# A change to a kernel

A Trainium2 kernel in raw Bass. Each change is traced through the code before it is run; then its result is given, and at the end why.

## The inputs

From the reference program:

~~~python
kernel_name = 'mk_adj_resnorm_d2_adj_r2_fa58e3'
~~~

The reference program's inputs, by name, type and shape:

~~~text
x: float32 [128, 128, 128]
adj: float32 [128, 128]
L0_gnn_Wg0: float32 [128, 128]
L0_gnn_bg0: float32 [128]
L0_gnn_Wg1: float32 [128, 128]
L0_gnn_bg1: float32 [128]
L0_gnn_Wih: float32 [4, 512, 128]
L0_gnn_Whh: float32 [4, 512, 128]
L0_gnn_bih: float32 [4, 512]
L0_gnn_bhh: float32 [4, 512]
L1_gnn_W1: float32 [256, 128]
L1_gnn_b1: float32 [256]
L1_gnn_g1: float32 [256]
L1_gnn_be1: float32 [256]
L1_gnn_W2: float32 [128, 256]
L1_gnn_b2: float32 [128]
L1_gnn_g2: float32 [128]
L1_gnn_be2: float32 [128]
~~~

## The kernel

This version passes the check below. Parts that the changes do not touch are left out, as marked.

~~~python
import math
from contextlib import ExitStack
import numpy as np
import concourse.bass as bass
from concourse import mybir
F32 = mybir.dt.float32
F16 = mybir.dt.float16
F32R = mybir.dt.float32r
ALU = mybir.AluOpType
ACT = mybir.ActivationFunctionType
P = 128
BANK = 512
EPS = 1e-5
GB = 8
SKIPS = (2, 3, 4)
W_SCALE = 2.0 ** 6
A_SCALE = 2.0 ** 4
H_SCALE = 2.0 ** 14
GATES_FIRST = ("i", "g", "o")
GATES_NEXT = ("i", "g", "f", "o")
GATE_AT = {"i": 0, "f": 1, "g": 2, "o": 3}
LSTM_JOBS = [("lstm", 1, c) for c in range(2)] + [("lstm", p, k) for p in SKIPS for k in range(p)]
def gates_of(job):
    return GATES_FIRST if job[1] == 1 or job[2] == 0 else GATES_NEXT
def columns_of(job):
    return BANK if job[1] == 1 else GB * (P // job[1])
def matmul_us(columns, passes):
    return passes * (columns / 2.4 + 2.5) / 1e3
ROUNDED_US = 0.235
MIX_US = 2 * matmul_us(2 * P + 7, 1)
WIDE_US = 2 * matmul_us(2 * BANK, 1)
def vector_us(columns, rate=1):
    return (77 + columns / rate) / 960 - 0.01
def scalar_us(columns, pointers):
    return (51 + 93 * pointers + columns / 1.2) / 1e3
FRONT_PAIRED = 3
BACK_WIDE = 2
LAST_APART = True
def front_stage(paired=False):
    ops, bank_free = [], None
    for stage, parts, before in (("mix0", 4, None), ("lin0", 1, "mix0"), ("lin1", 4, "lin0"), ("mix1", 4, "lin1")):
# ... lines 42 to 57 left out
BANK_OF = {"i": 0, "g": 1, "f": 2, "o": 0}
def bank_of(job, gate):
    return 2 if gate == "o" and gates_of(job) == GATES_FIRST else BANK_OF[gate]
def bank_reader(job, gate):
    return [n for n in gates_of(job) if bank_of(job, n) == BANK_OF[gate]][-1]
# ... lines 63 to 121 left out
        after = ("back", "mixed_low", min(n, 1)) if wide else ("back", "z_stats", n - 1) if n else ("back", "mixed_low", 1)
# ... lines 123 to 141 left out
def count_signals():
    total, at = {}, {}
    for _, op, _, _ in front_stage() + lstm_stage() + back_stage():
        name = signal_of(op)
        if name:
            total[name] = total.get(name, 0) + 1
            at[op] = total[name]
    return total, at
EARLIER = {
# ... lines 151 to 160 left out
SIGNAL_US = {"PE": {"ACT": 0.21, "DVE": 0.2, "PE": 4.0}, "ACT": {"PE": 0.29, "DVE": 0.16},
             "DVE": {"PE": 0.18, "DVE": 0.13, "ACT": 0.13, "POOL": 0.16}, "POOL": {"DVE": 0.2}}
AHEAD = {("DVE", "odd"): 0.1, ("DVE", "even"): 0.1, ("DVE", "front"): 0.3, ("DVE", "back"): -0.15,
         ("ACT", "back"): 0.4}
AHEAD_KIND = {("ACT", "mix0", "out"): 0.75, ("ACT", "lin0", "out"): -0.05, ("ACT", "lstm", 3): 0.05,
              ("ACT", "back", "z_stored"): -0.15, ("DVE", "back", "residual"): 0.1, ("DVE", "back", "stats"): 0.05}
AHEAD_LAST = {("back", 3): 0.15, ("front", 1): 0.1, ("back", 1): -0.2, ("front", 0): -0.05, ("odd", 0): -0.05}
AHEAD_OP = {
# ... lines 169 to 280 left out
def ahead(engine, stream, op, from_last):
    kind = op[0][0:2] if isinstance(op[0], tuple) else op[0:2]
    return (AHEAD_OP.get((engine, stream, op), 0) + AHEAD.get((engine, stream), 0) + AHEAD_KIND.get((engine, *kind), 0)
            + AHEAD_LAST.get((stream, from_last), 0))
# ... lines 285 to 293 left out
    at = dict.fromkeys(queue, 0)
# ... lines 295 to 319 left out
def cut_order(halves):
    order = plan_order(halves)
    cuts = [t for t, q, op in order["PE"] if op == ("mix0", "product", 0, 0) and q % 2 == 0]
    chunks = {e: [[(q - 2 * k, op) for t, q, op in ops
                   if (k == 0 or t >= cuts[k]) and (k + 1 == len(cuts) or t < cuts[k + 1])]
                  for k in range(len(cuts))] for e, ops in order.items()}
    runs = [(k0, k1) for k0 in range(1, len(cuts)) for k1 in range(k0 + 1, len(cuts))
            if all(c[k] == c[k0] for c in chunks.values() for k in range(k0, k1))
            and all(q + 2 * k0 >= by for c in chunks.values() for q, op in c[k0] for by, _ in EARLIER.get(op, ()))]
    return chunks, max(runs, key=lambda r: r[1] - r[0])
def gnn_lstm_kernel(nc, x, adj, adjT, w0, b0_rep, w1, b1_rep, wih1, b_ih, b_hh, wr, gw1, gw2, vec1, vec2, out):
    HALVES = x.shape[0]
    GROUPS = HALVES // 2
    HW = GB * P
    CHUNKS = HALVES * 2
    PER, AT = count_signals()
    CHUNK_OF, (LOOP_FROM, LOOP_TO) = cut_order(HALVES)
    x1_dram = nc.dram_tensor("x1_kept", [HALVES, P, HW], F32, kind="Internal").ap()
    with ExitStack() as ctx:
        def sb(name, shape, dt=F32):
            return ctx.enter_context(nc.sbuf_tensor(name, shape, dt))
        def sem(name):
            return ctx.enter_context(nc.semaphore(name))
# ... lines 343 to 345 left out
        ident = sb("ident", [P, P])
# ... lines 347 to 362 left out
        small = sb("small", [P, 16])
# ... lines 364 to 366 left out
        x_front = sb("x_front", [P, 2, BANK])
        mixed = sb("mixed", [P, 2, BANK])
        h0T_at = nc.sbuf_base
        h0T = sb("h0T", [P, 2, BANK])
        h1_lo = nc.alloc_sbuf_tensor_at("h1_lo", [P, 2, BANK], F32R, offset=h0T_at)
        h1_hi = sb("h1_hi", [P, 2, BANK], F32R)
        def two(name, shape, dt=F32):
            return [sb(f"{name}{h}", shape, dt) for h in range(2)]
        h_hi = two("h_hi", [P, P, GB], F16)
        h_lo = two("h_lo", [P, P, GB], F16)
        s_hi = two("s_hi", [P, BANK], F16)
        s_lo = two("s_lo", [P, BANK], F16)
        acts = {n: two(f"gate_{n}", [P, BANK]) for n in "igfo"}
        cell = two("cell", [P, BANK])
        rows_sb = sb("rows_sb", [P, 2, BANK])
        normed_sb = sb("normed_sb", [P, 2, BANK])
        rows = rows_sb
        normed = normed_sb
        scaled = [mixed, h0T, x_front, rows_sb]
        shapes = (("bn", (GB, 6)), ("comb", (3, GB)), ("veps", (GB,)), ("rstd", (GB,)), ("mean_rstd", (GB,)))
        terms = {name: [sb(name, [P, *shape])[:]] for name, shape in shapes}
        for u in range(1, 4):
            at = 96 * (u - 1)
            for name, shape in shapes:
                size = math.prod(shape)
                t = acts["i"][0][:, at:at + size]
                terms[name].append(t.rearrange("p (a n) -> p a n", a=shape[0]) if len(shape) > 1 else t)
                at += size
        bn, comb, veps, rstd, mean_rstd = (terms[name] for name, _ in shapes)
# ... lines 396 to 399 left out
        gate_bank = [[ctx.enter_context(nc.psum_tensor(f"gate_bank{h}{n}", [P, BANK], F32)) for n in range(3)]
                     for h in range(2)]
        front_bank = ctx.enter_context(nc.psum_tensor("front_bank", [P, BANK], F32))
        back_bank = ctx.enter_context(nc.psum_tensor("back_bank", [P, BANK], F32))
        setup_bank = gate_bank[1][2]
        row_bank = [gate_bank[0][0:2], gate_bank[1][0:2], [gate_bank[0][2], gate_bank[1][2]],
                    [front_bank, back_bank]]
# ... lines 407 to 425 left out
        S = {name: [sem(f"{name}{h}") for h in range(2)] if name in lstm_signals else sem(name) for name in PER}
# ... lines 427 to 441 left out
        r_ready = sem("r_ready")
        r_split = sem("r_split")
        r_high = sem("r_high")
        w2_ready = sem("w2_ready")
        z2_full = [sem(f"z2_full{m}") for m in range(4)]
        z2_kept = [sem(f"z2_kept{m}") for m in range(4)]
        z2_early = sem("early_z2_moments")
        sem_bn2 = sem("bn2_step")
        sem_bn2_pow = sem("bn2_pow")
        y_scaled = [[sem(f"y_scaled{n}{u}") for u in range(4)] for n in range(2)]
        x1_back = sem("x1_back")
        x1_back_end = sem("x1_back_end")
        bn2_mean = sem("bn2_mean")
        y_full = [sem(f"y_full{u}") for u in range(4)]
        y_mom = [sem(f"y_moments{u}") for u in range(4)]
        y_rstd = [sem(f"y_rstd{u}") for u in range(4)]
        y_norm = [sem(f"y_normed{u}") for u in range(4)]
        y_last = sem("y_last_normed")
        y_here = sem("y_normed_by_vector")
        y_out = sem("y_stored")
        y_shift = [sem(f"y_shift{u}") for u in range(4)]
        def signal(ins, op, h):
            name = signal_of(op)
            ins.then_inc(S[name][h] if name in lstm_signals else S[name], 1)
        def wait(eng, op, g, h):
            name = signal_of(op)
            if name in lstm_signals:
                eng.wait_ge(S[name][h], g * PER[name] + AT[op])
            else:
                eng.wait_ge(S[name], g * (2 * PER[name]) + (h * PER[name] + AT[op]))
        def wait_earlier(eng, op, g, h, by):
            h_then = (h - by) % 2
            g_then = g + (h - by) // 2 if (h - by) // 2 else g
            if not (isinstance(g_then, int) and g_then < 0):
                wait(eng, op, g_then, h_then)
        def loads(g, h, extra=0):
            return g * 32 + (16 * h + 16 + extra)
        def run(eng, engine, emit):
            def chunk(k, at):
                for q, op in CHUNK_OF[engine][at]:
                    emit(op, k + q // 2 if q // 2 else k, q % 2)
            for k in range(LOOP_FROM):
                chunk(k, k)
            with eng.Fori(LOOP_FROM, LOOP_TO) as k:
                chunk(k, LOOP_FROM)
            for k in range(LOOP_TO, len(CHUNK_OF[engine])):
                chunk(k, k)
        def paired(g, h):
            return isinstance(g, int) and 2 * g + h < FRONT_PAIRED
        def wide(g, h):
            return isinstance(g, int) and 2 * g + h >= HALVES - BACK_WIDE
        def agg(n):
            both = rows[:, n, :].bitcast(F16)
            return both[:, 0:BANK], both[:, BANK:2 * BANK]
        def front_to(g, h, n):
            return back_bank if paired(g, h) and n == 1 else front_bank
        def back_to(g, h, n):
            return gate_bank[0][n - 1] if wide(g, h) and n else back_bank
# ... lines 500 to 502 left out
        TURN = 8
        FIRST_SPLIT, SPLIT = (7,), (2, 6, 7)
        FIRST_RELUS, RELU_ORDER = (0, 1, 2, 3, 4, 7, 5, 6), (2, 0, 1, 6, 3, 4, 7, 5)
        def split_parts(c, k, j):
            return 2 * k + j + 1 if isinstance(c, int) and c == 0 else (
                c * (2 * len(SPLIT)) + (2 * k + j + 1 - 2 * (len(SPLIT) - len(FIRST_SPLIT))))
        def turn_order(c):
            return (FIRST_SPLIT, FIRST_RELUS) if isinstance(c, int) and c == 0 else (SPLIT, RELU_ORDER)
        w2_hi, w2_lo = (acts["g"][0][:].bitcast(F16)[:, 2 * P * n:2 * P * (n + 1)].rearrange("p (j n) -> p j n", j=2)
                        for n in range(2))
        r_parts = [t[:].bitcast(F16) for t in (x_front, mixed, rows_sb)]
        z2_bank = [gate_bank[0][0], gate_bank[1][0], gate_bank[0][2], gate_bank[1][2]]
        LAST = HALVES // 4 - 1
        free_at_start = [z2_kept, y_full, y_norm]
        FIRST_LOADS, LOADS = 4, 8
        STAY_WARM = 20
        WARM_UP = 8
        block = ctx.enter_context(nc.Block())
        def scale_z2(eng, n, t, u):
            eng.wait_ge(y_full[u], 2 * t + 1)
            eng.tensor_scalar(scaled[u][:, n, :],
                              z[:, bass.ds(8 * t + (2 * u + n), 1), 0, :].rearrange("p o n -> p (o n)"),
                              small[:, 1:2], small[:, 2:3], ALU.mult, ALU.add).then_inc(y_scaled[n][u], 1)
        def flat(t):
            return t.rearrange("p a n -> p (a n)")
        def last_z_bank(n):
            return last_bank[(0, 2, 1, 3)[n]]
        def half_of(dram, g, h):
            if isinstance(g, int):
                return dram[2 * g + h]
            return dram[bass.ds(2 * g + h, 1)].rearrange("o p n -> p (o n)")
        def x1_at(g, h):
            return z[:, bass.ds(4 * g + 2 * h, 2), 1, :]
        @block.sync
        def _(sp):
            sp.dma_start(x_front[:, 0, :], x[0][:, 0:BANK]).then_inc(sem_x_first, 16)
            sp.dma_start(x_front[:, 1, :], x[0][:, BANK:2 * BANK]).then_inc(sem_x, 16)
            for dst, src in ((adj_sb[:], adj), (w0_sb[:], w0), (bias0[:], b0_rep),
                             (w1_sb[:], w1)):
# ... lines 542 to 547 left out
            def next_front(g, h):
                wait(sp, ("mix0", "product", 1, 3), g, h)
                g_next, h_next = (g, 1) if h == 0 else (g + 1, 0)
                sp.dma_start(flat(x_front[:]), half_of(x, g_next, h_next)).then_inc(sem_x, 16)
            def back(g, h, more=True):
                wait(sp, ("back", "normed", 1), g, h)
                sp.dma_start(half_of(x1_dram, g, h), flat(normed[:])).then_inc(sem_kept, 16)
                if more:
                    wait(sp, ("back", "z", 3), g, h)
                    g_next, h_next = (g, 1) if h == 0 else (g + 1, 0)
                    sp.dma_start(flat(rows[:]), half_of(x, g_next, h_next)).then_inc(sem_xb, 16)
# ... lines 559 to 570 left out
            sp.wait_ge(last_normed, 2)
            sp.dma_start(x1_dram[HALVES - 1], flat(normed[:])).then_inc(sem_kept, 16)
            sp.wait_ge(sem_kept, 16 * HALVES)
            def fetch_x1(g, h, signal):
                for c in range(2):
                    sp.wait_ge(z2_full[2 * h + c], g + 1)
                sp.dma_start(x1_at(g, h), half_of(x1_dram, g, h).rearrange("p (a n) -> p a n", a=2)
                             ).then_inc(signal, 16)
# ... lines 579 to 583 left out
            def store(t, u):
                g, h = 2 * t + u // 2, u % 2
                sp.wait_ge(y_norm[u], t + 2)
                sp.dma_start(half_of(out, g, h).rearrange("p (a n) -> p a n", a=2), x1_at(g, h)).then_inc(y_out, 16)
            with sp.Fori(0, LAST) as t:
# ... lines 589 to 594 left out
            for n in range(2):
                if n == 0:
                    sp.wait_ge(y_last, 1)
                else:
                    sp.wait_ge(y_here, 2)
                sp.dma_start(out[HALVES - 1][:, n * BANK:(n + 1) * BANK], z[:, CHUNKS - 2 + n, 1, :]
                             ).then_inc(y_out, 16)
            sp.wait_ge(y_out, 16 * (HALVES + 1))
        @block.gpsimd
        def _(pool):
            for pair in free_at_start:
                for s in pair:
                    pool.sem_inc(s, 1)
            nc.gpsimd.memset(ident[:], 0.0).then_inc(sem_ident, 1)
            nc.gpsimd.memset(neg_half[:], -0.5).then_inc(sem_ident, 1)
            pool.wait_ge(sem_ident, 2)
            nc.gpsimd.affine_select(out=ident[:], in_=ident[:], compare_op=ALU.not_equal, fill=1.0, base=0,
                                    pattern=[[-1, P]], channel_multiplier=1).then_inc(sem_ident, 1)
            pool.wait_ge(sem_degree, 4)
            nc.gpsimd.tensor_tensor(small[:, 3:4], small[:, 2:3], neg_half[:, 0:1], ALU.pow).then_inc(sem_setup_pool, 1)
            def emit(op, g, h):
                wait(pool, ("back", "moments", 2), g, h)
                signal(nc.gpsimd.tensor_tensor(rstd[0][:], veps[0][:], neg_half[:], ALU.pow), op, h)
            run(pool, "POOL", emit)
            for n in range(2):
                at = slice(4 * n, 4 * n + 4)
                pool.wait_ge(last_moments, 4 * n + 4)
                nc.gpsimd.tensor_tensor(rstd[0][:, at], veps[0][:, at], neg_half[:, at], ALU.pow).then_inc(last_rstd, 1)
            pool.wait_ge(sem_bn1, 2)
            nc.gpsimd.tensor_tensor(small[:, 6:8], small[:, 4:6], neg_half[:, 0:2], ALU.pow).then_inc(sem_bn1_pow, 1)
            for c in range(CHUNKS // TURN):
                split, relus = turn_order(c)
                for k, m in enumerate(split):
                    parts = r_parts[SPLIT.index(m)]
                    pool.wait_ge(r_ready, c * (2 * TURN) + (2 * relus.index(m) + 2))
                    if c > 1 or (c and m in FIRST_SPLIT):
                        pool.wait_ge(z2_full[m % 4], (c - 1) * (TURN // 4) + (m // 4 + 1))
                    for j in range(2):
                        nc.gpsimd.tensor_copy(parts[:, j, 0:BANK], z[:, c * TURN + m, j, :]).then_inc(r_high, 1)
                    for j in range(2):
                        pool.wait_ge(r_high, split_parts(c, k, j))
                        nc.gpsimd.tensor_tensor(parts[:, j, BANK:2 * BANK], z[:, c * TURN + m, j, :],
                                                parts[:, j, 0:BANK], ALU.subtract).then_inc(r_split, 1)
            pool.wait_ge(sem_bn2, 2)
            nc.gpsimd.tensor_tensor(small[:, 13:14], small[:, 12:13], neg_half[:, 0:1], ALU.pow).then_inc(sem_bn2_pow, 1)
            pool.wait_ge(sem_bn2, 3)
            for u in range(4):
                scale_z2(pool, 1, 0, u)
            def row_powers(t, u, at=slice(0, GB), seen=0):
                first_twice = 1 if u == 0 and not seen and not (isinstance(t, int) and t == 0) else 0
                done = t + 1 + first_twice + seen
                pool.wait_ge(y_mom[u], 4 * done)
                nc.gpsimd.tensor_tensor(rstd[u][:, at], veps[u][:, at], neg_half[:, at], ALU.pow).then_inc(y_rstd[u], 1)
                pool.wait_ge(y_rstd[u], done)
                nc.gpsimd.tensor_tensor(mean_rstd[u][:, at], comb[u][:, 2, at], rstd[u][:, at], ALU.mult
                                        ).then_inc(y_shift[u], 1)
            for u in range(4):
                if u == 0:
                    row_powers(0, 0, slice(0, 4))
                    row_powers(0, 0, slice(4, 8), 1)
                else:
                    row_powers(0, u)
                scale_z2(pool, 1, 1, u)
            for t in range(1, LAST + 1):
                for u in range(4):
                    if t < LAST:
                        pool.wait_ge(y_mom[u], 4 * (t + 1 + (u == 0)))
                        scale_z2(pool, 1, t + 1, u)
                    row_powers(t, u)
        def window(t, p, k):
            nw = P // p
            return t[:, k:k + p * (nw - 1) + 1:p, :]
        def by_node(t):
            return t.rearrange("p (w b) -> p w b", b=GB)
        @block.tensor
        def _(pe):
            mm = nc.tensor.matmul
            def keep_warm(bank, count):
                for _ in range(count):
                    mm(bank[:], s_hi[0][:, 0:P], s_hi[0][:], start=True, stop=True)
# ... lines 675 to 677 left out
            def emit(op, g, h):
                if op == ("lin0", "product", 0, 0) and isinstance(g, int) and (g, h) == (0, 0):
                    pe.wait_ge(sem_first, 16 * FIRST_LOADS)
                    mm(setup_bank[:, 0:P], bias0[:], adjT_sb[:], start=True, stop=True).then_inc(sem_setup_pe, 1)
                if isinstance(op[0], tuple):
                    lstm_product(op, g, h)
# ... lines 684 to 792 left out
                def high_part(dst, w, v, start):
                    mm(dst, w[0], v[0], start=start, stop=False)
                    mm(dst, w[1], v[0], start=False, stop=False)
# ... lines 796 to 835 left out
            for n in range(4):
# ... lines 837 to 840 left out
                mm(last_z_bank(n)[:], gw1_lo[:, n % 2, :], high, start=False, stop=False)
                mm(last_z_bank(n)[:], gw1_hi[:, n % 2, :], low, start=False, stop=True).then_inc(last_z, 1)
            keep_warm(warm_bank, STAY_WARM)
            pe.wait_ge(w2_ready, 3)
            def z2_turn(c):
                split, relus = turn_order(c)
                for m in range(TURN):
                    to = z2_bank[m % 4][:]
                    pe.wait_ge(z2_kept[m % 4], c * (TURN // 4) + (m // 4 + 1))
                    if m in split:
                        parts = r_parts[SPLIT.index(m)]
# ... lines 852 to 857 left out
                    else:
                        for j in range(2):
                            pe.wait_ge(r_ready, c * (2 * TURN) + (2 * relus.index(m) + j + 1))
                            last = mm(to, gw2_sb[:, j, :],
                                      z[:, bass.ds(c * TURN + m, 1), j, :].rearrange("p o n -> p (o n)"),
                                      start=(j == 0), stop=(j == 1))
                    last.then_inc(z2_full[m % 4], 1)
            z2_turn(0)
            with pe.Fori(1, CHUNKS // TURN) as c:
                z2_turn(c)
            def x1_rows(t, u, n, first):
                return mm(row_bank[u][n][:], ident[:],
                          z[:, bass.ds(8 * t + (2 * u + n), 1), 1, :].rearrange("p o n -> p (o n)"),
                          start=first, stop=not first, skip_group_check=True)
            def rows_out(t, u, x1_there=()):
                pe.wait_ge(y_norm[u], t + 1)
                for n in range(2):
                    to = row_bank[u][n]
                    pe.wait_ge(y_scaled[n][u], t + 1)
                    for b in range(4):
                        at = slice(b * P, (b + 1) * P)
                        if n in x1_there:
                            last = mm(to[:, at], scaled[u][:, n, at], ident[:], start=False, stop=(b == 3),
                                      skip_group_check=True)
                        else:
                            mm(to[:, at], scaled[u][:, n, at], ident[:],
                               start=(b == 0), stop=False, is_transpose=True, skip_group_check=True)
                    if n not in x1_there:
                        last = x1_rows(t, u, n, False)
                    last.then_inc(y_full[u], 1)
            pe.wait_ge(x1_back, 16 * (HALVES - 2))
            for u in range(2):
                pe.wait_ge(z2_kept[u], CHUNKS // 4 + 1)
            for u, n in ((0, 0), (0, 1), (1, 0)):
                x1_rows(0, u, n, True)
            for m in range(2, 4):
                pe.wait_ge(z2_kept[m], CHUNKS // 4 + 1)
            for u in range(4):
                rows_out(0, u, ((0, 1), (0,), (), ())[u])
            pe.wait_ge(x1_back_end, 32)
            with pe.Fori(1, HALVES // 4) as t:
                for u in range(4):
                    rows_out(t, u)
        @block.scalar
        def _(act):
            activation = nc.scalar.activation
            act.dma_start(adjT_sb[:], adjT).then_inc(sem_adjT, 16)
            act.wait_ge(sem_zeros, 1)
            activation(small[:, 0:1], s_hi[0][:, 0:1], ACT.Sigmoid)
            def weights_high(s):
                activation(w_hi[:, s], w_stage[:, s], ACT.Copy, scale=W_SCALE).then_inc(sem_high, 1)
            def first_weights():
                act.wait_ge(sem_wr, 16)
                weights_high(0)
            def other_weights():
                weights_high(1)
                weights_high(2)
                activation(gw1_hi[:], gw1_stage, ACT.Copy, scale=W_SCALE).then_inc(sem_high, 1)
            first_pair = {(0, ("mix1", "out", 1)): first_weights, (1, ("lin0", "out", 1)): other_weights}
            def emit(op, g, h):
                emit_one(op, g, h)
                if isinstance(g, int) and g == 0 and (h, op) in first_pair:
                    first_pair[h, op]()
# ... lines 921 to 969 left out
            for n in range(4):
                act.wait_ge(last_z_stats, n + 1)
                activation(z[:, CHUNKS - 2 + n // 2, n % 2, :], last_z_bank(n)[:], ACT.Identity,
                           bias=v1_sb[:, 0, n % 2:n % 2 + 1], scale=1.0 / (W_SCALE * A_SCALE)).then_inc(last_z_stored, 1)
            act.wait_ge(last_z_stored, 4)
            act.wait_ge(sem_loaded, 16 * LOADS)
            act.wait_ge(sem_bn1, 3)
            def relus(c):
                for m in turn_order(c)[1]:
                    for j in range(2):
                        at = z[:, bass.ds(c * TURN + m, 1), j, :].rearrange("p o n -> p (o n)")
                        activation(at, at, ACT.Relu, bias=small[:, 10 + j:11 + j], scale=small[:, 8 + j:9 + j]
                                   ).then_inc(r_ready, 1)
            relus(0)
            with act.Fori(1, CHUNKS // TURN) as c:
                relus(c)
            def normed_rows(t, u, sets=range(2)):
                for n in sets:
                    for b in range(4):
                        at = z[:, bass.ds(8 * t + (2 * u + n), 1), 1, b * P:(b + 1) * P]
                        ins = activation(at.rearrange("p o n -> p (o n)"), row_bank[u][n][:, b * P:(b + 1) * P],
                                         ACT.Identity, bias=mean_rstd[u][:, 4 * n + b:4 * n + b + 1],
                                         scale=rstd[u][:, 4 * n + b:4 * n + b + 1])
                return ins
            act.wait_ge(sem_bn2, 3)
            for t, u in ((0, 1), (0, 2), (0, 3), (1, 0)):
                act.wait_ge(y_full[u], 2 * t + 1)
                activation(scaled[u][:, 0, :], z[:, 8 * t + 2 * u, 0, :], ACT.Identity, bias=small[:, 2:3],
                           scale=small[:, 1:2]).then_inc(y_scaled[0][u], 1)
            for n in range(2):
                act.wait_ge(y_shift[0], n + 1)
                ins = normed_rows(0, 0, (n,))
            ins.then_inc(y_norm[0], 1)
            for u in range(1, 4):
                act.wait_ge(y_shift[u], 1)
                normed_rows(0, u).then_inc(y_norm[u], 1)
            with act.Fori(1, LAST) as t:
                for u in range(4):
                    act.wait_ge(y_shift[u], t + 1 + (u == 0))
                    normed_rows(t, u).then_inc(y_norm[u], 1)
            for u in range(4):
                act.wait_ge(y_shift[u], LAST + 1 + (u == 0))
                normed_rows(LAST, u, range(2) if u < 2 else range(1)).then_inc(y_last if u == 3 else y_norm[u], 1)
        @block.vector
        def _(dve):
            ve = nc.vector
            ve.memset(s_hi[0][:], 0.0).then_inc(sem_zeros, 1)
            dve.wait_ge(sem_adjT, 16)
            dve.wait_ge(sem_first, 16 * FIRST_LOADS)
            dve.wait_ge(sem_ident, 3)
            scratch = normed_sb
            ve.tensor_copy(ident16[:], ident[:])
            ve.tensor_tensor(scratch[:, 0, 0:P], adj_sb[:], ident[:], ALU.mult)
            ve.tensor_tensor(scratch[:, 0, P:2 * P], adj_sb[:], adjT_sb[:], ALU.add)
            ve.tensor_tensor(adj_sb[:], adj_sb[:], ident[:], ALU.add).then_inc(sem_degree, 1)
            dve.wait_ge(sem_degree, 1)
            ve.tensor_tensor(scratch[:, 1, 0:P], scratch[:, 0, P:2 * P], scratch[:, 0, 0:P], ALU.subtract
                             ).then_inc(sem_degree, 1)
            dve.wait_ge(sem_degree, 2)
            ve.reduce_sum(small[:, 1:2], scratch[:, 1, 0:P], mybir.AxisListType.X).then_inc(sem_degree, 1)
            dve.wait_ge(sem_degree, 3)
            ve.tensor_scalar_add(small[:, 2:3], small[:, 1:2], 1.0).then_inc(sem_degree, 1)
            dve.wait_ge(sem_setup_pe, 1)
            ve.tensor_copy(bias0[:], setup_bank[:, 0:P]).then_inc(sem_degree, 1)
            dve.wait_ge(sem_degree, 5)
            def over4(t):
                return t[:].unsqueeze(1).broadcast_to([P, 4, P])
            def split_input_weights():
                dve.wait_ge(sem_loaded, 16 * LOADS)
                ve.tensor_copy(wih1_hi[:], wih1_stage).then_inc(sem_wih, 1)
                dve.wait_ge(sem_wih, 1)
                ve.tensor_tensor(wih1_lo[:], wih1_stage, wih1_hi[:].bitcast(F32), ALU.subtract).then_inc(sem_wih, 1)
                ve.tensor_tensor(lstm_bias[:], lstm_bias[:], bhh_sb[:], ALU.add).then_inc(sem_setup, 1)
                dve.wait_ge(sem_setup_pool, 1)
                ve.tensor_scalar(normed_sb[:, 1, P:2 * P], ident[:], small[:, 3:4], None, ALU.mult).then_inc(sem_setup, 1)
            def split_weights(s):
                if s == 0:
                    dve.wait_ge(sem_wr, 16)
                dve.wait_ge(sem_high, s + 1)
                for m in range(2):
                    last = ve.scalar_tensor_tensor(out=w_lo[:, s, m, :], in0=w_stage[:, s, m, :], scalar=W_SCALE,
                                                   in1=w_hi[:, s, m, :], op0=ALU.mult, op1=ALU.subtract)
                last.then_inc(sem_split, 1)
            def prepare_back():
                dve.wait_ge(sem_high, 4)
                ve.scalar_tensor_tensor(out=gw1_lo[:], in0=gw1_stage, scalar=W_SCALE, in1=gw1_hi[:], op0=ALU.mult,
                                        op1=ALU.subtract).then_inc(sem_split, 1)
            def scale_ahat():
                dve.wait_ge(sem_setup_pe, 2)
                ve.tensor_scalar(ahatT[:], setup_bank[:, 0:P], small[:, 3:4], A_SCALE, ALU.mult, ALU.mult).then_inc(sem_ahat, 1)
            first_half = {
                ("lin0", "biased", 1): split_input_weights,
# ... lines 1062 to 1067 left out
            def emit(op, g, h):
# ... lines 1069 to 1088 left out
                if isinstance(g, int) and (g, h) == (0, 0) and op in first_half:
                    first_half[op]()
            def row_stats(t, bn_t, n):
                for b in range(4):
                    last = ve.bn_stats(bn_t[:, 4 * n + b, :], t[:, b * P:(b + 1) * P])
                return last
            def row_moments(bn_t, comb_t, veps_t, step):
                mean_e, m2_e, mean_o, m2_o = (bn_t[:, :, n] for n in (1, 2, 4, 5))
                apart, m2, mean = (comb_t[:, n, :] for n in range(3))
# ... lines 1098 to 1107 left out
            def normalize(src, dst, comb_t, rstd_t, n):
                for b in range(4 * n, 4 * n + 4):
                    at = slice(b * P, (b + 1) * P)
                    last = ve.tensor_scalar(flat(dst[:])[:, at], flat(src[:])[:, at], comb_t[:, 2, b:b + 1],
                                            rstd_t[:, b:b + 1], ALU.subtract, ALU.mult)
                return last
            def back_rows(op, g, h):
# ... lines 1115 to 1136 left out
                elif what == "mixed_low":
                    wait(dve, ("back", "mixed", n), g, h)
                    high, low = agg(n)
                    ins = ve.tensor_tensor(low, back_to(g, h, n)[:], high, ALU.subtract)
# ... lines 1141 to 1182 left out
            def early_aggregate(j):
                ve.bn_aggr(mv[:, j, :], z_moments[:, j, 0:CHUNKS - 2, :].rearrange("p c s -> p (c s)")
                           ).then_inc(early_moments, 1)
            wait(dve, ("back", "z_stats", 3), GROUPS - 1, 0)
            dve.wait_ge(sem_x, 16 * HALVES)
            for n in range(2):
                at = slice(4 * n, 4 * n + 4)
                dve.wait_ge(last_tokens, n + 1)
                ve.scalar_tensor_tensor(out=rows[:, n, :], in0=last_mix_bank[n][:], scalar=1.0 / H_SCALE,
                                        in1=x_front[:, n, :], op0=ALU.mult, op1=ALU.add).then_inc(last_residual, 1)
                dve.wait_ge(last_residual, n + 1)
                row_stats(rows[:, n, :], bn[0], n).then_inc(last_moments, 1)
                for step in range(3):
                    dve.wait_ge(last_moments, 4 * n + step + 1)
                    row_moments(bn[0][:, at, :], comb[0][:, :, at], veps[0][:, at], step).then_inc(last_moments, 1)
            dve.wait_ge(sem_kept, 16 * (HALVES - 1))
            for n in range(2):
                dve.wait_ge(last_rstd, n + 1)
                normalize(rows, normed, comb[0], rstd[0], n).then_inc(last_normed, 1)
            for n in range(2):
                early_aggregate(n)
# ... lines 1204 to 1211 left out
            for n in range(4):
                dve.wait_ge(last_z, n + 1)
                ve.bn_stats(z_moments[:, n % 2, CHUNKS - 2 + n // 2, :], last_z_bank(n)[:]).then_inc(last_z_stats, 1)
            dve.wait_ge(early_moments, 3)
            dve.wait_ge(last_z_stats, 4)
            for j in range(2):
                last = ve.bn_aggr(mv[:, j, :], z_moments[:, j, :, :].rearrange("p c s -> p (c s)")[:, 6 * (CHUNKS - 2) - 3:])
            last.then_inc(sem_bn1, 1)
            dve.wait_ge(sem_bn1, 1)
            scale = 1.0 / (W_SCALE * A_SCALE)
            ve.tensor_scalar(small[:, 4:6], mv[:, 0:2, 1], scale ** 2, EPS, ALU.mult, ALU.add).then_inc(sem_bn1, 1)
            ve.scalar_tensor_tensor(out=small[:, 14:16], in0=mv[:, 0:2, 0], scalar=-scale, in1=v1_sb[:, 0, :],
                                    op0=ALU.mult, op1=ALU.subtract).then_inc(bn1_mean, 1)
            dve.wait_ge(bn1_mean, 1)
            ve.tensor_tensor(small[:, 12:14], small[:, 14:16], v1_sb[:, 1, :], ALU.mult).then_inc(bn1_mean, 1)
            dve.wait_ge(bn1_mean, 2)
            dve.wait_ge(sem_bn1_pow, 1)
            ve.tensor_tensor(small[:, 8:10], small[:, 6:8], v1_sb[:, 1, :], ALU.mult)
            for j in range(2):
                last = ve.scalar_tensor_tensor(out=small[:, 10 + j:11 + j], in0=small[:, 12 + j:13 + j],
                                               scalar=small[:, 6 + j:7 + j], in1=v1_sb[:, 2, j:j + 1],
                                               op0=ALU.mult, op1=ALU.add)
            last.then_inc(sem_bn1, 1)
            ve.tensor_scalar(gw2_sb[:], gw2_sb[:], W_SCALE, None, ALU.mult).then_inc(w2_ready, 1)
            dve.wait_ge(w2_ready, 1)
            ve.tensor_copy(w2_hi, gw2_sb[:]).then_inc(w2_ready, 1)
            dve.wait_ge(w2_ready, 2)
            ve.tensor_tensor(w2_lo, gw2_sb[:], w2_hi, ALU.subtract).then_inc(w2_ready, 1)
            def z2_stats(c, m):
                dve.wait_ge(z2_full[m], c + 1)
                return ve.bn_stats(z_moments[:, 0, bass.ds(4 * c + m, 1), :].rearrange("p o s -> p (o s)"), z2_bank[m][:])
            def keep_z2(c, m):
                ve.tensor_scalar(z[:, bass.ds(4 * c + m, 1), 0, :].rearrange("p o n -> p (o n)"),
                                 z2_bank[m][:], 1.0 / W_SCALE, v2_sb[:, 0:1], ALU.mult, ALU.add).then_inc(z2_kept[m], 1)
            def z2_triples(c):
                return z_moments[:, 0, :, :].rearrange("p c s -> p (c s)")[:, max(6 * c - 3, 0):]
            def early_z2(c0, c1, turn):
                dve.wait_ge(z2_early, 3 * turn + 1)
                ve.bn_aggr(mv[:, 0, :], z2_triples(c0)[:, 0:6 * (c1 - c0) + (3 if c0 else 0)]).then_inc(z2_early, 1)
                dve.wait_ge(z2_early, 3 * turn + 2)
                ve.memset(z_moments[:, 0, c1 - 1, 3:4], float(BANK * c1))
                ve.tensor_copy(z_moments[:, 0, c1 - 1, 4:5], mv[:, 0, 0:1])
                ve.tensor_scalar(z_moments[:, 0, c1 - 1, 5:6], mv[:, 0, 1:2], float(BANK * c1), None, ALU.mult
                                 ).then_inc(z2_early, 1)
            QUARTERS = CHUNKS // 4
# ... lines 1257 to 1277 left out
            dve.wait_ge(z2_early, 7)
            ve.bn_aggr(mv[:, 0, :], z2_triples(CHUNKS - 4)).then_inc(sem_bn2, 1)
            dve.wait_ge(sem_bn2, 1)
            ve.tensor_scalar(small[:, 12:13], mv[:, 0, 1:2], 1.0 / W_SCALE ** 2, EPS, ALU.mult, ALU.add
                             ).then_inc(sem_bn2, 1)
            ve.scalar_tensor_tensor(out=small[:, 14:15], in0=mv[:, 0, 0:1], scalar=-1.0 / W_SCALE, in1=v2_sb[:, 0:1],
                                    op0=ALU.mult, op1=ALU.subtract).then_inc(bn2_mean, 1)
            dve.wait_ge(bn2_mean, 1)
            ve.tensor_tensor(small[:, 15:16], small[:, 14:15], v2_sb[:, 1:2], ALU.mult).then_inc(bn2_mean, 1)
            keep_z2(QUARTERS - 1, 3)
            dve.wait_ge(bn2_mean, 2)
            dve.wait_ge(sem_bn2_pow, 1)
            ve.tensor_tensor(small[:, 1:2], small[:, 13:14], v2_sb[:, 1:2], ALU.mult)
            ve.scalar_tensor_tensor(out=small[:, 2:3], in0=small[:, 15:16], scalar=small[:, 13:14], in1=v2_sb[:, 2:3],
                                    op0=ALU.mult, op1=ALU.add).then_inc(sem_bn2, 1)
            def row_steps(bn_t, comb_t, veps_t, step):
                mean_e, m2_e, mean_o, m2_o = (bn_t[:, :, n] for n in (1, 2, 4, 5))
                apart, m2, minus_mean = (comb_t[:, n, :] for n in range(3))
                if step == 0:
                    ve.scalar_tensor_tensor(out=m2, in0=m2_e, scalar=P * EPS, in1=m2_o, op0=ALU.add, op1=ALU.add)
                    return ve.tensor_tensor(apart, mean_e, mean_o, ALU.subtract)
                if step == 1:
                    ve.scalar_tensor_tensor(out=minus_mean, in0=apart, scalar=-0.5, in1=mean_o, op0=ALU.mult,
                                            op1=ALU.subtract)
                    return ve.scalar_tensor_tensor(out=veps_t, in0=apart, scalar=0.25, in1=apart, op0=ALU.mult,
                                                   op1=ALU.mult)
                return ve.scalar_tensor_tensor(out=veps_t, in0=m2, scalar=1.0 / P, in1=veps_t, op0=ALU.mult,
                                               op1=ALU.add)
            def row_terms(t, u, scaled_next, sets=range(2), seen=0):
                first_twice = 1 if u == 0 and not seen and not (isinstance(t, int) and t == 0) else 0
                at = slice(4 * sets[0], 4 * sets[-1] + 4)
                for n in sets:
                    dve.wait_ge(y_full[u], 2 * t + n + 2)
                    last = row_stats(row_bank[u][n], bn[u], n)
                last.then_inc(y_mom[u], 1)
                for step in range(3):
                    dve.wait_ge(y_mom[u], 4 * (t + first_twice + seen) + step + 1)
                    row_steps(bn[u][:, at, :], comb[u][:, :, at], veps[u][:, at], step).then_inc(y_mom[u], 1)
                    if step == 1 and scaled_next:
                        scale_z2(dve, 0, *scaled_next)
            dve.wait_ge(sem_bn2, 3)
            scale_z2(dve, 0, 0, 0)
            row_terms(0, 0, None, (0,))
            row_terms(0, 0, None, (1,), 1)
            for u in range(1, 4):
                row_terms(0, u, (1, u))
            with dve.Fori(1, LAST) as t:
                for u in range(4):
                    row_terms(t, u, (t + 1, u))
            for u in range(4):
                row_terms(LAST, u, None)
            for u in range(2, 4):
                dve.wait_ge(y_shift[u], LAST + 1)
                for b in range(4):
                    last = ve.tensor_scalar(z[:, 8 * LAST + 2 * u + 1, 1, b * P:(b + 1) * P],
                                            row_bank[u][1][:, b * P:(b + 1) * P], rstd[u][:, 4 + b:5 + b],
                                            mean_rstd[u][:, 4 + b:5 + b], ALU.mult, ALU.add)
                last.then_inc(y_here, 1)
        return nc
INPUTS = ("x", "adj", "adjT", "w0", "b0_rep", "w1", "b1_rep", "wih1", "b_ih", "b_hh", "wr", "gw1", "gw2",
          "vec1", "vec2")
def kernel(**inputs):
# ... lines 1340 to 1364 left out
    for name in INPUTS:
        arrays[f"in_{name}"] = np.ascontiguousarray(laid[name])
        args.append(nc.dram_tensor(f"in_{name}", arrays[f"in_{name}"].shape, F32, kind="ExternalInput").ap())
    out = nc.dram_tensor("out", (nb // GB, P, GB * P), F32, kind="ExternalOutput").ap()
# ... lines 1369 to 1372 left out
~~~

## The check

Each version is built for the chip and then run in the instruction-level simulator with its race detector on. The run must end, and the outputs must be finite and agree with the reference within bounds. A version can fail by a data race, a semaphore race, a deadlock, NaN or inf, wrong values, a read of memory that it has not written, or a refusal by the build. The simulator fills memory that was never written with NaN and refuses most reads of bytes that still belong to an earlier tile. The race detector takes semaphore waits and drains, with what follows from them, as order. Queue order serves between TensorE's matmuls and transposes, except in the row-tile case below; on another engine it does not order a compute instruction's write after an earlier compute instruction's read, whatever the distance. It also counts as data races, when nothing orders them, two engines on one PSUM bank and 32-partition quadrant, reads included; two matmuls from different row tiles of one tiling mode into one bank and quadrant; and two Pool instructions in which different Q7 cores both read or both write the same 16 partitions, the cores being counted from each operand's start partition. A wait on an engine's compute instruction covers its earlier compute instructions. Most reads of SBUF or PSUM bytes last written under another tensor's name are refused, padding included.

## Change 1, to the kernel above

~~~diff
--- before.py
+++ after.py
@@ -382,7 +382,7 @@
         normed_sb = sb("normed_sb", [P, 2, BANK])
         rows = rows_sb
         normed = normed_sb
-        scaled = [mixed, h0T, x_front, rows_sb]
+        scale_diag, shift_diag, ones = (h0T[:, 0, n * P:(n + 1) * P] for n in range(3))
         shapes = (("bn", (GB, 6)), ("comb", (3, GB)), ("veps", (GB,)), ("rstd", (GB,)), ("mean_rstd", (GB,)))
         terms = {name: [sb(name, [P, *shape])[:]] for name, shape in shapes}
         for u in range(1, 4):
@@ -448,7 +448,7 @@
         z2_early = sem("early_z2_moments")
         sem_bn2 = sem("bn2_step")
         sem_bn2_pow = sem("bn2_pow")
-        y_scaled = [[sem(f"y_scaled{n}{u}") for u in range(4)] for n in range(2)]
+        z2_terms = sem("z2_terms_ready")
         x1_back = sem("x1_back")
         x1_back_end = sem("x1_back_end")
         bn2_mean = sem("bn2_mean")
@@ -513,16 +513,13 @@
         r_parts = [t[:].bitcast(F16) for t in (x_front, mixed, rows_sb)]
         z2_bank = [gate_bank[0][0], gate_bank[1][0], gate_bank[0][2], gate_bank[1][2]]
         LAST = HALVES // 4 - 1
-        free_at_start = [z2_kept, y_full, y_norm]
+        free_at_start = [z2_kept, y_norm]
         FIRST_LOADS, LOADS = 4, 8
         STAY_WARM = 20
         WARM_UP = 8
         block = ctx.enter_context(nc.Block())
-        def scale_z2(eng, n, t, u):
-            eng.wait_ge(y_full[u], 2 * t + 1)
-            eng.tensor_scalar(scaled[u][:, n, :],
-                              z[:, bass.ds(8 * t + (2 * u + n), 1), 0, :].rearrange("p o n -> p (o n)"),
-                              small[:, 1:2], small[:, 2:3], ALU.mult, ALU.add).then_inc(y_scaled[n][u], 1)
+        def rows_full(t, u, n):
+            return 2 * t + n + (4 if u == 0 else 1)
         def flat(t):
             return t.rearrange("p a n -> p (a n)")
         def last_z_bank(n):
@@ -637,9 +634,6 @@
                                                 parts[:, j, 0:BANK], ALU.subtract).then_inc(r_split, 1)
             pool.wait_ge(sem_bn2, 2)
             nc.gpsimd.tensor_tensor(small[:, 13:14], small[:, 12:13], neg_half[:, 0:1], ALU.pow).then_inc(sem_bn2_pow, 1)
-            pool.wait_ge(sem_bn2, 3)
-            for u in range(4):
-                scale_z2(pool, 1, 0, u)
             def row_powers(t, u, at=slice(0, GB), seen=0):
                 first_twice = 1 if u == 0 and not seen and not (isinstance(t, int) and t == 0) else 0
                 done = t + 1 + first_twice + seen
@@ -648,18 +642,12 @@
                 pool.wait_ge(y_rstd[u], done)
                 nc.gpsimd.tensor_tensor(mean_rstd[u][:, at], comb[u][:, 2, at], rstd[u][:, at], ALU.mult
                                         ).then_inc(y_shift[u], 1)
-            for u in range(4):
-                if u == 0:
-                    row_powers(0, 0, slice(0, 4))
-                    row_powers(0, 0, slice(4, 8), 1)
-                else:
-                    row_powers(0, u)
-                scale_z2(pool, 1, 1, u)
+            row_powers(0, 0, slice(0, 4))
+            row_powers(0, 0, slice(4, 8), 1)
+            for u in range(1, 4):
+                row_powers(0, u)
             for t in range(1, LAST + 1):
                 for u in range(4):
-                    if t < LAST:
-                        pool.wait_ge(y_mom[u], 4 * (t + 1 + (u == 0)))
-                        scale_z2(pool, 1, t + 1, u)
                     row_powers(t, u)
         def window(t, p, k):
             nw = P // p
@@ -869,21 +857,22 @@
                 return mm(row_bank[u][n][:], ident[:],
                           z[:, bass.ds(8 * t + (2 * u + n), 1), 1, :].rearrange("p o n -> p (o n)"),
                           start=first, stop=not first, skip_group_check=True)
+            def shift_in(to):
+                for b in range(4):
+                    mm(to[:, b * P:(b + 1) * P], ones, shift_diag, start=False, stop=False, skip_group_check=True)
+            def z2_rows(t, u, n, b, stop):
+                at = slice(b * P, (b + 1) * P)
+                return mm(row_bank[u][n][:, at],
+                          z[:, 8 * t + 2 * u + n, 0, at], scale_diag,
+                          start=False, stop=stop, skip_group_check=True)
             def rows_out(t, u, x1_there=()):
                 pe.wait_ge(y_norm[u], t + 1)
                 for n in range(2):
-                    to = row_bank[u][n]
-                    pe.wait_ge(y_scaled[n][u], t + 1)
+                    if n not in x1_there:
+                        x1_rows(t, u, n, True)
+                    shift_in(row_bank[u][n])
                     for b in range(4):
-                        at = slice(b * P, (b + 1) * P)
-                        if n in x1_there:
-                            last = mm(to[:, at], scaled[u][:, n, at], ident[:], start=False, stop=(b == 3),
-                                      skip_group_check=True)
-                        else:
-                            mm(to[:, at], scaled[u][:, n, at], ident[:],
-                               start=(b == 0), stop=False, is_transpose=True, skip_group_check=True)
-                    if n not in x1_there:
-                        last = x1_rows(t, u, n, False)
+                        last = z2_rows(t, u, n, b, b == 3)
                     last.then_inc(y_full[u], 1)
             pe.wait_ge(x1_back, 16 * (HALVES - 2))
             for u in range(2):
@@ -892,10 +881,21 @@
                 x1_rows(0, u, n, True)
             for m in range(2, 4):
                 pe.wait_ge(z2_kept[m], CHUNKS // 4 + 1)
-            for u in range(4):
-                rows_out(0, u, ((0, 1), (0,), (), ())[u])
+            pe.wait_ge(z2_terms, 2)
+            for b in range(4):
+                z2_rows(0, 0, 0, b, False)
+                pe.wait_ge(z2_terms, 3)
+                mm(row_bank[0][0][:, b * P:(b + 1) * P], ones, shift_diag, start=False, stop=(b == 3),
+                   skip_group_check=True).then_inc(y_full[0], 1)
+            shift_in(row_bank[0][1])
+            for b in range(4):
+                last = z2_rows(0, 0, 1, b, b == 3)
+            last.then_inc(y_full[0], 1)
+            rows_out(0, 1, (0,))
+            for u in range(2, 4):
+                rows_out(0, u)
             pe.wait_ge(x1_back_end, 32)
-            with pe.Fori(1, HALVES // 4) as t:
+            for t in range(1, HALVES // 4):
                 for u in range(4):
                     rows_out(t, u)
         @block.scalar
@@ -983,22 +983,16 @@
             relus(0)
             with act.Fori(1, CHUNKS // TURN) as c:
                 relus(c)
-            def normed_rows(t, u, sets=range(2)):
-                for n in sets:
-                    for b in range(4):
-                        at = z[:, bass.ds(8 * t + (2 * u + n), 1), 1, b * P:(b + 1) * P]
-                        ins = activation(at.rearrange("p o n -> p (o n)"), row_bank[u][n][:, b * P:(b + 1) * P],
-                                         ACT.Identity, bias=mean_rstd[u][:, 4 * n + b:4 * n + b + 1],
-                                         scale=rstd[u][:, 4 * n + b:4 * n + b + 1])
+            def normed_rows(t, u, first=0, count=GB):
+                for k in range(first, first + count):
+                    n, b = k // 4, k % 4
+                    at = z[:, bass.ds(8 * t + (2 * u + n), 1), 1, b * P:(b + 1) * P]
+                    ins = activation(at.rearrange("p o n -> p (o n)"), row_bank[u][n][:, b * P:(b + 1) * P],
+                                     ACT.Identity, bias=mean_rstd[u][:, k:k + 1], scale=rstd[u][:, k:k + 1])
                 return ins
-            act.wait_ge(sem_bn2, 3)
-            for t, u in ((0, 1), (0, 2), (0, 3), (1, 0)):
-                act.wait_ge(y_full[u], 2 * t + 1)
-                activation(scaled[u][:, 0, :], z[:, 8 * t + 2 * u, 0, :], ACT.Identity, bias=small[:, 2:3],
-                           scale=small[:, 1:2]).then_inc(y_scaled[0][u], 1)
             for n in range(2):
                 act.wait_ge(y_shift[0], n + 1)
-                ins = normed_rows(0, 0, (n,))
+                ins = normed_rows(0, 0, 4 * n, 4)
             ins.then_inc(y_norm[0], 1)
             for u in range(1, 4):
                 act.wait_ge(y_shift[u], 1)
@@ -1009,7 +1003,7 @@
                     normed_rows(t, u).then_inc(y_norm[u], 1)
             for u in range(4):
                 act.wait_ge(y_shift[u], LAST + 1 + (u == 0))
-                normed_rows(LAST, u, range(2) if u < 2 else range(1)).then_inc(y_last if u == 3 else y_norm[u], 1)
+                normed_rows(LAST, u, 0, GB if u < 2 else 4).then_inc(y_last if u == 3 else y_norm[u], 1)
         @block.vector
         def _(dve):
             ve = nc.vector
@@ -1232,6 +1226,7 @@
                                                scalar=small[:, 6 + j:7 + j], in1=v1_sb[:, 2, j:j + 1],
                                                op0=ALU.mult, op1=ALU.add)
             last.then_inc(sem_bn1, 1)
+            ve.memset(ones, 1.0).then_inc(z2_terms, 1)
             ve.tensor_scalar(gw2_sb[:], gw2_sb[:], W_SCALE, None, ALU.mult).then_inc(w2_ready, 1)
             dve.wait_ge(w2_ready, 1)
             ve.tensor_copy(w2_hi, gw2_sb[:]).then_inc(w2_ready, 1)
@@ -1303,29 +1298,35 @@
                                                    op1=ALU.mult)
                 return ve.scalar_tensor_tensor(out=veps_t, in0=m2, scalar=1.0 / P, in1=veps_t, op0=ALU.mult,
                                                op1=ALU.add)
-            def row_terms(t, u, scaled_next, sets=range(2), seen=0):
+            def row_terms(t, u, sets=range(2), seen=0, between=()):
                 first_twice = 1 if u == 0 and not seen and not (isinstance(t, int) and t == 0) else 0
                 at = slice(4 * sets[0], 4 * sets[-1] + 4)
                 for n in sets:
-                    dve.wait_ge(y_full[u], 2 * t + n + 2)
-                    last = row_stats(row_bank[u][n], bn[u], n)
+                    if isinstance(t, int) and (t, u, n) == (0, 0, 0):
+                        for b in range(4):
+                            dve.wait_ge(y_full[0], b + 1)
+                            last = ve.bn_stats(bn[0][:, b, :], row_bank[0][0][:, b * P:(b + 1) * P])
+                    else:
+                        dve.wait_ge(y_full[u], rows_full(t, u, n))
+                        last = row_stats(row_bank[u][n], bn[u], n)
                 last.then_inc(y_mom[u], 1)
                 for step in range(3):
                     dve.wait_ge(y_mom[u], 4 * (t + first_twice + seen) + step + 1)
                     row_steps(bn[u][:, at, :], comb[u][:, :, at], veps[u][:, at], step).then_inc(y_mom[u], 1)
-                    if step == 1 and scaled_next:
-                        scale_z2(dve, 0, *scaled_next)
+                    if between:
+                        between[step]()
             dve.wait_ge(sem_bn2, 3)
-            scale_z2(dve, 0, 0, 0)
-            row_terms(0, 0, None, (0,))
-            row_terms(0, 0, None, (1,), 1)
+            for k, to in enumerate((scale_diag, shift_diag)):
+                ve.tensor_scalar(to, ident[:], small[:, 1 + k:2 + k], None, ALU.mult).then_inc(z2_terms, 1)
+            row_terms(0, 0, (0,))
+            row_terms(0, 0, (1,), 1)
             for u in range(1, 4):
-                row_terms(0, u, (1, u))
+                row_terms(0, u)
             with dve.Fori(1, LAST) as t:
                 for u in range(4):
-                    row_terms(t, u, (t + 1, u))
+                    row_terms(t, u)
             for u in range(4):
-                row_terms(LAST, u, None)
+                row_terms(LAST, u)
             for u in range(2, 4):
                 dve.wait_ge(y_shift[u], LAST + 1)
                 for b in range(4):
~~~

### Trace

1. The hunks, in order.
- `scaled` is replaced by `scale_diag`, `shift_diag`, `ones`, columns 0:128, 128:256, 256:384 of `h0T[:, 0]`.
- `y_scaled` is replaced by `z2_terms`.
- `y_full` leaves `free_at_start`; `scale_z2` goes; `rows_full` is new.
- Pool loses its `sem_bn2 >= 3` wait, all `scale_z2` calls and the `y_mom` waits before them.
- TensorE gains `shift_in` and `z2_rows`; `rows_out` opens with `x1_rows(..., True)`.
- TensorE handles `row_bank[0][0]` block by block, with one `y_full[0]` increment per block; the `Fori` over `t` is unrolled.
- ScalarE: `normed_rows` is re-indexed; the four scaling activations and their waits go.
- VectorE: `memset(ones)`; per-block `bn_stats` for `(0, 0, 0)`; two diagonals built from `ident` and `small[:, 1:3]`.

2. `z2_terms` counts. The memset gives 1, `scale_diag` 2, `shift_diag` 3, all from VectorE. TensorE waits for 2 before the first `z2_rows` (reads `scale_diag`) and for 3 before the first `mm(..., ones, shift_diag, ...)`. A wait on an engine's compute instruction covers its earlier compute instructions, so `ones` is written too. The diagonals read `small[:, 1:3]` behind `dve.wait_ge(sem_bn2, 3)`, whose third increment sits on the write of `small[:, 2:3]`, after that of `small[:, 1:2]`.

3. `y_full` counts, now starting at 0. For `u = 0`, `t = 0`: four blocks give 1 to 4, bank `n = 1` gives 5; `rows_full(0, 0, 1) = 0 + 1 + 4 = 5`. At `t = 1` the increments give 6 and 7; `rows_full(1, 0, 0) = 6`, `rows_full(1, 0, 1) = 7`. For `u = 1` to 3: `t = 0` gives 1 and 2, and `rows_full` gives 1 and 2; at `t = LAST` it gives `2*LAST + 1` and `2*LAST + 2`, the totals reached. Only TensorE increments, in order. The counts agree on every trip.

4. The per-block path on `row_bank[0][0]`, which is `gate_bank[0][0]`, shape `[P, 512]` fp32: one 2 KiB bank across all four quadrants.
TensorE:
`z2_rows(0, 0, 0, b, False)`, `pe.wait_ge(z2_terms, 3)`, `mm(row_bank[0][0][:, b * P:(b + 1) * P], ones, shift_diag, ...).then_inc(y_full[0], 1)`.
VectorE:
`dve.wait_ge(y_full[0], b + 1)`, `ve.bn_stats(bn[0][:, b, :], row_bank[0][0][:, b * P:(b + 1) * P])`.
- `b = 0`: TensorE writes columns 0:128 twice, `y_full[0] = 1`. VectorE reads columns 0:128.
- `b = 1`: TensorE writes columns 128:256. Its only wait is `z2_terms >= 3`, already met at `b = 0`.
- `b = 3`: TensorE writes 384:512; VectorE's reads for `b = 0, 1, 2` have waited for 1, 2, 3 only.

Does any line order the `bn_stats` of block 0 with the matmuls of block 1? After them it would need `y_full[0] >= 2`; it waits for 1. Before them it would need a TensorE wait on a signal, direct or through other engines, that covers that `bn_stats`. The third `z2_terms` increment is on the `shift_diag` write, earlier on VectorE than `row_terms(0, 0, (0,))`. The per-block `bn_stats` carry no increment except the last (`y_mom[0]`), on which TensorE does not wait. The read of block 0 and the writes of blocks 1 to 3 are therefore unordered.

5. Do disjoint columns save it? The Trainium skill, "PSUM — Partial Sum Buffer", states that two engines on one bank and quadrant collide even at different addresses, and that guarding goes by bank and quadrant. It allows a partial sum to be read in mid-group only when the read is synchronised. The check counts two engines on one bank and quadrant as a data race. Both accesses span 128 partitions of `gate_bank[0][0]`. The earlier code waited on `y_full[u] >= 2*t + n + 2`, raised by the bank's last matmul; the new path reads while six matmuls into the bank remain. This race exists on every schedule, since no semaphore chain joins the pair.

6. The bytes of `h0T`. `h1_lo` is allocated at `offset=h0T_at` and aliases them. The new names are views of `h0T`, and each is written by VectorE under `h0T` before TensorE reads it (step 2); the ranges read are exactly those written. Is the early `memset(ones)` ordered after the last front-stage access to `h0T` or `h1_lo`? It follows `dve.wait_ge(last_z, n + 1)` for `n = 0..3`, which covers all earlier TensorE instructions, and the last half's rows depend on its front stage. The front-stage lines of ScalarE and VectorE are left out, so this is closed only for TensorE. Pool's `r_parts` use `x_front`, `mixed`, `rows_sb`, not `h0T`.

7. Accumulation. `x1_rows(t, u, n, True)` writes all 512 columns with `start=True`, which clears the bank's bits and sets them on every column; the later `start=False` matmuls add. `z2_rows` gives `out[m, j] = sum_p z[p, m] * diag[p, j] = z[j, m] * scale[j]`, the scaled transpose. `shift_in` gives `sum_p 1 * shift_diag[p, j] = shift[j]`. With `x1` this equals the old sum. For `(0, 0, 0)`, `(0, 0, 1)` and `(0, 1, 0)` the opening `x1_rows` ran earlier, and `rows_out(0, 1, (0,))` skips it only for `n = 0`. All operands are fp32 SBUF, 128 by 128.

8. TensorE now reads `z[:, chunk, 0, :]` itself. VectorE's `keep_z2` writes it and raises `z2_kept[m]`; TensorE waits `z2_kept[m] >= CHUNKS // 4 + 1` for all four `m` before the first `z2_rows`, the full count including the initial 1. The stationary operand now has a static index, because the loop over `t` is a Python loop. `x1_rows` keeps `bass.ds` with integer arguments, a form already given integers at `t = 0`.

9. Bank reuse. `rows_out` waits `y_norm[u] >= t + 1`: ScalarE's `normed_rows(t - 1, u)`, which waited `y_shift[u]`, Pool, `y_mom[u]`, hence VectorE's statistics of that bank. At `t = 0`, `row_bank[2]` (`gate_bank[0][2]`, `gate_bank[1][2]`) is freed by `z2_kept[2]` and `z2_kept[3]`; `row_bank[1][0]` by `z2_kept[1]`. The remaining banks were last used in earlier phases whose lines are partly left out. ScalarE's `normed_rows(0, 0, 0, 4)` reads `row_bank[0][0]` after `y_shift[0] >= 1`, downstream of `y_full[0] >= 4`.

10. Removed waits. Pool's `row_powers` still waits `y_mom[u] >= 4 * done`, so it runs after VectorE's moments. ScalarE's lost `sem_bn2 >= 3` guarded `small[:, 1:3]`, which it no longer reads. VectorE's rewrite of `bn[u]`, `comb[u]`, `veps[u]` at `t` follows `y_full[u]`, thus `y_norm[u]` and Pool's reads at `t - 1`. Every wait has its increments, and no cycle appears. In `normed_rows`, `k = 4*n + b` reproduces the old indices, and `count=4` matches `range(1)`.

11. Weighing. Counts, arithmetic and first writes close in steps 2, 3, 6, 7 and 8. The `memset(ones)` against unseen front-stage lines is only a possible fault. The bank conflict of steps 4 and 5 is certain on every schedule: VectorE's `bn_stats` on block 0 of `gate_bank[0][0]` is unordered with TensorE's matmuls into block 1. The forecast is a data race on that PSUM bank.

Verdict before the run: it fails with a data race (chance of passing: 3 in 100).

### Result

The version failed with a data race.

~~~text
PsumBankConflict: PSUM bank conflict (core 0): DVE READ(gate_bank00) and the earlier PE WRITE(gate_bank00) both use PSUM bank 0, partitions 0-31, and nothing orders them: the earlier instruction is PE instruction #4181 and engine DVE is only synchronized with PE instructions through #4175.
Prior Instruction I-4292 :  PE Matmult wait:S[z2_terms_ready]>=3 out=[dt.float32@gate_bank00_set+384:[[512, 128], [1, 128]]] in=[dt.float32@h0T_set+128:[[1024, 128], [1, 128]], dt.float32@h0T_set+256:[[1024, 128], [1, 128]]] start_tensor_calc=False stop_tensor_calc=True tile_size=(128, 128) tile_position=(0, 0)  update:S[y_full0]++1
Current Instruction I-9051 : DVE BNStats wait:S[y_full0]>=1 out=[dt.float32@bn_set:[[48, 128], [1, 6]]] in=[dt.float32@gate_bank00_set:[[512, 128], [1, 128]]] 
~~~

## Trying a fix

Steps 4 and 5 found it: the `BNStats` that waits for `y_full0` >= 1 reads `gate_bank00` against PE #4181, block 3's write at +384, with PE known only through #4175. The reader must wait for the fourth increment, on the bank's last matmul; the matmuls can stay.

~~~diff
--- before.py
+++ after.py
@@ -1305,5 +1305,5 @@
                     if isinstance(t, int) and (t, u, n) == (0, 0, 0):
                         for b in range(4):
-                            dve.wait_ge(y_full[0], b + 1)
+                            dve.wait_ge(y_full[0], 4)
                             last = ve.bn_stats(bn[0][:, b, :], row_bank[0][0][:, b * P:(b + 1) * P])
                     else:
~~~

The fourth `y_full[0]` increment follows every matmul into `row_bank[0][0]`, and TensorE refills that bank only after `y_norm[0]` >= 2, downstream of these statistics. It equals `rows_full(0, 0, 0)`; later counts are unchanged, and TensorE reaches 4 without waiting for VectorE, so no deadlock arises. Other printed bank readers already wait for whole banks. What remains is a fault hidden behind the first, most likely in `h0T` ordering on left-out lines or accuracy. Chance of passing: 88 in 100.

The patched version passed the check.

The pass confirms the cause: with `dve.wait_ge(y_full[0], 4)` all writes into the bank precede its statistics, which cures the fault (not run on a chip). It gives up the early block-by-block statistics. "must wait for the fourth increment" is too strong: TensorE waits on the reads would also order them. "without waiting for VectorE" is false: TensorE waits for `z2_terms`, though those increments precede the statistics. The special case could fold into `rows_full(0, 0, 0)`.

## Why change 1 failed

The rule comes from the check: two engines on one PSUM bank and 32-partition quadrant need an order, whatever the columns. The Trainium skill, "PSUM — Partial Sum Buffer", agrees: such an overlap raises `PSUM_COLLISION` and colliding reads mostly return wrong data, so a chip would be harmed where the two overlap (not run). Before the change, `last.then_inc(y_full[u], 1)` came once per bank, on its last matmul.

The trace in hindsight. The forecast was right, and steps 4 and 5 decided it. Step 11 named block 1, while the message names block 3; step 4 covered blocks 1 to 3. Step 7 is false in "All operands are fp32 SBUF, 128 by 128": the moving operand of `x1_rows` is 128 by 512. Step 9 wrongly leaves `row_bank[0][0]` among the remaining banks of earlier phases: it is `z2_bank[0]`, freed by the printed wait on `z2_kept[0]`. Steps 6 and 9 rested partly on left-out lines. The patched version leaves `ve.memset(ones, 1.0)`, the diagonals and `rows_out` unchanged, which settles those doubts for the simulator's check only.

To carry over. When a change lets VectorE or ScalarE start on part of a PSUM bank early, check that its wait covers every earlier matmul into that bank and quadrant, and that TensorE waits for the read before any later one. Disjoint columns of one bank give no protection.
